# First version of a hand-synchronised, five-engine cross-attention kernel with residual and layer norm: setup, per-batch loop and drain

A Trainium2 kernel in raw Bass, reviewed for correctness before it was run.

## The reference

~~~python
import numpy as np
import jax
import jax.numpy as jnp
def _softmax(x, axis=-1):
    return jax.nn.softmax(x, axis=axis)
def _gelu(x):
    return jax.nn.gelu(x, approximate=True)
def _silu(x):
    return jax.nn.silu(x)
def _sigmoid(x):
    return jax.nn.sigmoid(x)
def _layernorm(x, axis=-1, eps=1e-05):
    m = jnp.mean(x, axis=axis, keepdims=True)
    v = jnp.var(x, axis=axis, keepdims=True)
    return (x - m) / jnp.sqrt(v + eps)
def _scatter_add(tgt, idx, src, axis=0):
    return tgt.at[idx].add(src)
def _segment_sum(src, seg, n):
    return jax.ops.segment_sum(src, seg, n)
kernel_name = 'mk_xattn_seq_d1_seqx_r4_1e6724'
def setup_inputs(seed: int=0):
    np.random.seed(seed)
    _w = jnp.asarray
    def _rec_inputs():
        import jax
        import jax.numpy as jnp
        _rk = jax.random.key(seed)
        x = 7.22e-05 + 1 * jax.random.normal(jax.random.fold_in(_rk, 1), (4, 1024, 256), jnp.float32)
        _lenS = 1024 - jax.random.randint(jax.random.fold_in(_rk, 7), (4,), 0, max(1, 1024 // 4) + 1, jnp.int32)
        _lenS2 = 77 - jax.random.randint(jax.random.fold_in(_rk, 8), (4,), 0, max(1, 77 // 4) + 1, jnp.int32)
        _ctx_1024P = jax.random.normal(jax.random.fold_in(_rk, 11), (4, 16, 256), jnp.float32)
        _ctx_1024c = jax.random.dirichlet(jax.random.fold_in(_rk, 511), 0.3 * jnp.ones((16,), jnp.float32), (4, 77))
        _ctx_1024t = jnp.einsum('bsk,bkd->bsd', _ctx_1024c, _ctx_1024P)
        _ctx_1024t = _ctx_1024t * jax.lax.rsqrt(jnp.mean(jnp.square(_ctx_1024t)) + 1e-12) * 0.953939
        ctx_1024 = 4.13588e-05 + 0.999923 * (_ctx_1024t + 0.3 * jax.random.normal(jax.random.fold_in(_rk, 611), (4, 77, 256), jnp.float32))
        _validS = jnp.arange(1024)[None, :] < _lenS[:, None]
        _validS2 = jnp.arange(77)[None, :] < _lenS2[:, None]
        _causal = jnp.tril(jnp.ones((1024, 1024), dtype=bool))
        mask_BxSxS2_ik1 = jnp.where(jnp.broadcast_to(_validS2[:, None, :], (4, 1024, 77)), 1, 0).astype(jnp.int32)
        return (x, ctx_1024, mask_BxSxS2_ik1)
    x, ctx_1024, mask_BxSxS2_ik1 = _rec_inputs()
    def _L0_xattn_setup():
        import jax, jax.numpy as jnp
        import numpy as np
        D_MODEL = 256
        N_HEAD = 16
        D_K = D_MODEL // N_HEAD
        LN_EPS = 1e-05
        def _split_heads(x, W):
            B, S, _ = x.shape
            y = jnp.einsum('bsd,ed->bse', x, W)
            return y.reshape(B, S, N_HEAD, D_K).transpose(0, 2, 1, 3)
        key = jax.random.key(seed)
        ks = jax.random.split(key, 9)
        B, S = (4, 512)
        scale = 1.0 / np.sqrt(D_MODEL)
        return {'query': jax.random.normal(ks[0], (B, S, D_MODEL), jnp.float32), 'key': jax.random.normal(ks[1], (B, S, D_MODEL), jnp.float32), 'value': jax.random.normal(ks[2], (B, S, D_MODEL), jnp.float32), 'mask': jax.random.randint(ks[3], (B, S, S), 0, 2, jnp.int32), 'W_Q': jax.random.normal(ks[4], (D_MODEL, D_MODEL), jnp.float32) * scale, 'W_K': jax.random.normal(ks[5], (D_MODEL, D_MODEL), jnp.float32) * scale, 'W_V': jax.random.normal(ks[6], (D_MODEL, D_MODEL), jnp.float32) * scale, 'W_O': jax.random.normal(ks[7], (D_MODEL, D_MODEL), jnp.float32) * scale, 'gamma': jnp.ones((D_MODEL,), jnp.float32), 'beta': jnp.zeros((D_MODEL,), jnp.float32)}
    _L0_xattn_all = _L0_xattn_setup()
    _L0_xattn_in = {k: v for k, v in _L0_xattn_all.items() if k in ('W_Q', 'W_K', 'W_V', 'W_O', 'gamma', 'beta')}
    del _L0_xattn_all
    return {'x': x, 'ctx_1024': ctx_1024, 'mask_BxSxS2_ik1': mask_BxSxS2_ik1, 'L0_xattn_W_Q': _L0_xattn_in['W_Q'], 'L0_xattn_W_K': _L0_xattn_in['W_K'], 'L0_xattn_W_V': _L0_xattn_in['W_V'], 'L0_xattn_W_O': _L0_xattn_in['W_O'], 'L0_xattn_gamma': _L0_xattn_in['gamma'], 'L0_xattn_beta': _L0_xattn_in['beta']}
def reference(x, ctx_1024, mask_BxSxS2_ik1, L0_xattn_W_Q, L0_xattn_W_K, L0_xattn_W_V, L0_xattn_W_O, L0_xattn_gamma, L0_xattn_beta):
    import jax
    import jax.numpy as jnp
    def _L0_xattn_ref(query, key, value, mask, W_Q, W_K, W_V, W_O, gamma, beta):
        import jax, jax.numpy as jnp
        import numpy as np
        D_MODEL = 256
        N_HEAD = 16
        D_K = D_MODEL // N_HEAD
        LN_EPS = 1e-05
        def _split_heads(x, W):
            B, S, _ = x.shape
            y = jnp.einsum('bsd,ed->bse', x, W)
            return y.reshape(B, S, N_HEAD, D_K).transpose(0, 2, 1, 3)
        residual = query
        B, S, _ = query.shape
        q = _split_heads(query, W_Q)
        k = _split_heads(key, W_K)
        v = _split_heads(value, W_V)
        scores = jnp.einsum('bhqd,bhkd->bhqk', q, k) / np.sqrt(D_K)
        scores = jnp.where(mask[:, None, :, :] == 1, jnp.float32(-1000000000.0), scores)
        p = jax.nn.softmax(scores, axis=-1)
        ctx = jnp.einsum('bhqk,bhkd->bhqd', p, v)
        concat = ctx.transpose(0, 2, 1, 3).reshape(B, S, D_MODEL)
        out = jnp.einsum('bsd,ed->bse', concat, W_O) + residual
        mu = jnp.mean(out, axis=-1, keepdims=True)
        var = jnp.mean((out - mu) ** 2, axis=-1, keepdims=True)
        return (out - mu) * jax.lax.rsqrt(var + LN_EPS) * gamma + beta
    x = _L0_xattn_ref(x, ctx_1024, ctx_1024, mask_BxSxS2_ik1, L0_xattn_W_Q, L0_xattn_W_K, L0_xattn_W_V, L0_xattn_W_O, L0_xattn_gamma, L0_xattn_beta)
    return x
_drawn_inputs = setup_inputs
def setup_inputs(seed=0):
    import zlib
    import numpy as np
    out = dict(_drawn_inputs(seed))
    spreads = {'L0_xattn_gamma': (1.0, 0.2), 'L0_xattn_beta': (0.0, 0.1)}
    factors = {}
    for name, (base, spread) in spreads.items():
        noise = np.random.default_rng([zlib.crc32(name.encode()), seed]).standard_normal(out[name].shape)
        drawn = base * np.exp(spread * noise) if base else spread * noise
        out[name] = jnp.asarray(drawn.astype(out[name].dtype))
    for name, factor in factors.items():
        out[name] = (out[name] * factor).astype(out[name].dtype)
    return out
~~~

## The kernel

A first version; none has passed the check yet.

The kernel computes 16-head cross-attention over 77 keys, then the output projection, residual and layer norm, on eight blocks of 512 queries, with every semaphore written by hand. Queries and keys are split into fp16 high and low parts and stacked with mask rows and a negated-max row, so that one matmul yields masked, max-shifted scores. A ones column in V yields the softmax denominator. Setup prepares weights, keys, values and the first two query blocks. A loop over batches then overlaps the scores of block n with the maxima of n+1, the preparation of n+2 and the output of n-1.

~~~python
from contextlib import ExitStack
import concourse.bass as bass
from concourse import mybir
F32 = mybir.dt.float32
F16 = mybir.dt.float16
I32 = mybir.dt.int32
ALU = mybir.AluOpType
ACT = mybir.ActivationFunctionType
AX = mybir.AxisListType
P = 128
BATCH = 4
SEQ = 1024
D = 256
HEADS = 16
DK = D // HEADS
KEYS = 77
EPS = 1e-5
BLOCK = 512
BLOCKS = BATCH * SEQ // BLOCK
TILES = BLOCK // P
HALVES = D // P
PAIRS = HEADS // 2
STEPS = PAIRS
QROWS = 3 * DK
MASK_ROW = QROWS
MAX_ROW = MASK_ROW + KEYS
KROWS = MAX_ROW + 1
BIG = 32768.0
GROUPS = [(0, 6), (6, 12), (12, 16)]
UNITS = len(GROUPS) * TILES
UNITS_AT = [2, 2, 3, 3, 2, 0, 0, 0]
UNIT_START = [sum(UNITS_AT[:s]) for s in range(STEPS)]
RLOADS = 4
KSCALE = 1.0 / float(DK) ** 0.5
def cross_attention(nc, x, ctx_in, mask, w_q, w_k, w_v, w_o, gamma, beta, out):
    stack = ExitStack()
    with stack:
        def sb(name, shape, dt=F32):
            return stack.enter_context(nc.sbuf_tensor(name, shape, dt))
        def ps(name, shape, dt=F32):
            return stack.enter_context(nc.psum_tensor(name, shape, dt))
        def sem(name):
            return stack.enter_context(nc.semaphore(name))
        q_scratch = [nc.dram_tensor(f"q_scratch{i}", [2, D, BLOCK], F16, kind="Internal").ap() for i in range(2)]
        k_scratch = nc.dram_tensor("k_scratch", [2, D, BATCH, KEYS], F16, kind="Internal").ap()
        x_all = sb("x_all", [P, BLOCKS * TILES, D])
        mask_all = sb("mask_all", [P, BLOCKS * TILES, KEYS], I32)
        w_in = [sb(f"w_in{i}", [P, HALVES, D]) for i in range(4)]
        w_t = [sb(f"w_t{i}", [P, HALVES, D]) for i in range(4)]
        ctx_sb = sb("ctx_sb", [KEYS, BATCH, D])
        ctx_t = sb("ctx_t", [P, HALVES, BATCH * KEYS])
        k16 = sb("k16", [P, 2, HALVES, BATCH * KEYS], F16)
        kb_all = sb("kb_all", [QROWS, BATCH, HEADS, KEYS], F16)
        kb_scores = sb("kb_scores", [KROWS, HEADS, KEYS], F16)
        kb_max = sb("kb_max", [KROWS, HEADS, KEYS], F16)
        kb_tail = sb("kb_tail", [KEYS + 1, HEADS, KEYS], F16)
        v_all = sb("v_all", [P, BATCH, HEADS, 32])
        v_now = sb("v_now", [P, HEADS, 32])
        ident = sb("ident", [P, P])
        ident16 = sb("ident16", [P, P], F16)
        gamma_sb = sb("gamma_sb", [P, D])
        beta_sb = sb("beta_sb", [P, D])
        minus_half = sb("minus_half", [P, TILES])
        mask_eq = sb("mask_eq", [P, TILES, KEYS])
        all_masked = sb("all_masked", [P, TILES])
        not_full = sb("not_full", [P, TILES])
        not_full_big = sb("not_full_big", [P, TILES])
        mask16 = sb("mask16", [P, TILES, KEYS], F16)
        mask_t = [sb(f"mask_t{i}", [KEYS, BLOCK], F16) for i in range(2)]
        xs = sb("xs", [P, TILES, D])
        x_t = sb("x_t", [P, HALVES, BLOCK])
        q16 = sb("q16", [P, 2, HALVES, BLOCK], F16)
        R = [sb(f"R{i}", [KROWS, HEADS, BLOCK], F16) for i in range(2)]
        neg_max = sb("neg_max", [P, TILES, HEADS])
        neg_max_t = sb("neg_max_t", [HEADS, BLOCK], F16)
        probs = sb("probs", [P, PAIRS, 2, BLOCK])
        ctx_q = sb("ctx_q", [P, 2, BLOCK // 32, 32])
        rden = sb("rden", [P, 2, BLOCK // 32])
        ctx_n = sb("ctx_n", [P, HALVES, BLOCK // 32, 32])
        ctx_e = [sb(f"ctx_e{i}", [P, HALVES, BLOCK]) for i in range(2)]
        y = [sb(f"y{i}", [P, TILES, D]) for i in range(2)]
        bn = sb("bn", [P, TILES, 6])
        mean_var = sb("mean_var", [P, TILES, 2])
        var_eps = sb("var_eps", [P, TILES])
        rstd = sb("rstd", [P, TILES])
        scores_ps = [ps(f"scores_ps{i}", [P, 2, BLOCK]) for i in range(2)]
        max_ps = [ps(f"max_ps{i}", [P, BLOCK]) for i in range(2)]
        pv_ps = ps("pv_ps", [P, BLOCK])
        work_ps = ps("work_ps", [P, BLOCK])
        work16 = work_ps[:, :].bitcast(F16)
        s_w = [sem(f"s_w{i}") for i in range(4)]
        s_ctx = sem("s_ctx")
        s_gb = sem("s_gb")
        s_x = [sem(f"s_x{i}") for i in range(BLOCKS)]
        s_mask = [sem(f"s_mask{i}") for i in range(2)]
        s_ident = sem("s_ident")
        s_zero = sem("s_zero")
        s_setup = sem("s_setup")
        w_t_done, w_t_ready = sem("w_t_done"), sem("w_t_ready")
        c_t_done, c_t_ready = sem("c_t_done"), sem("c_t_ready")
        k_done, k_high, k_low = sem("k_done"), sem("k_high"), sem("k_low")
        v_done, v_ready, v_ones = sem("v_done"), sem("v_ready"), sem("v_ones")
        s_k_out = sem("s_k_out")
        s_kb = sem("s_kb")
        tail_ready, s_tail = sem("tail_ready"), sem("s_tail")
        kb_scores_ready, kb_max_ready, v_now_ready = sem("kb_scores_ready"), sem("kb_max_ready"), sem("v_now_ready")
        eq_ready, full_ready, not_full_ready, mask16_ready = sem("eq_ready"), sem("full_ready"), sem("not_full_ready"), sem("mask16_ready")
        xs_ready = sem("xs_ready")
        mask_t_done, mask_t_ready = sem("mask_t_done"), sem("mask_t_ready")
        x_t_done, x_t_ready = sem("x_t_done"), sem("x_t_ready")
        q_done, q_high, q_low = sem("q_done"), sem("q_high"), sem("q_low")
        s_q_out = sem("s_q_out")
        s_R = [[sem(f"s_R{i}_{g}") for g in range(len(GROUPS))] for i in range(2)]
        max_done, max_reduced = sem("max_done"), sem("max_reduced")
        nm_done, nm_ready, s_nm = sem("nm_done"), sem("nm_ready"), sem("s_nm")
        scores_done, exp_done = sem("scores_done"), sem("exp_done")
        pv_done, pv_turned = sem("pv_done"), sem("pv_turned")
        rden_ready, ctx_normed, ctx_e_ready = sem("rden_ready"), sem("ctx_normed"), sem("ctx_e_ready")
        out_done, out_ready = sem("out_done"), sem("out_ready")
        y_ready, bn_ready, mv_ready, ve_ready, rstd_ready = sem("y_ready"), sem("bn_ready"), sem("mv_ready"), sem("ve_ready"), sem("rstd_ready")
        y_normed, y_gamma, y_beta = sem("y_normed"), sem("y_gamma"), sem("y_beta")
        s_store = [sem(f"s_store{i}") for i in range(2)]
        x_rows = x.rearrange("b (t p) d -> p (b t) d", p=P)
        mask_rows = mask.rearrange("b (t p) k -> p (b t) k", p=P)
        out_rows = out.rearrange("b (t p) d -> p (b t) d", p=P)
        block = stack.enter_context(nc.Block())
        def batches(eng, body):
            body(0, True, False)
            with eng.Fori(1, BATCH - 1) as b:
                body(b, False, False)
            body(BATCH - 1, False, True)
        def store_q(sp, m, par, b):
            sp.wait_ge(q_high, HALVES * (m + 1))
            sp.wait_ge(q_low, HALVES * (m + 1))
            if not isinstance(b, int) or b > 0:
                for g in range(len(GROUPS)):
                    sp.wait_ge(s_R[par][g], 16 * RLOADS * b)
            sp.dma_start(q_scratch[par].rearrange("l (t p) q -> p l t q", p=P), q16[:, :, :, :]).then_inc(s_q_out, 16)
            sp.wait_ge(s_q_out, 16 * (m + 1))
            sp.wait_ge(mask_t_ready, m + 1)
        def load_R(sp, m, par, b, g):
            lo, hi = GROUPS[g]
            for r, part in enumerate((0, 0, 1)):
                sp.dma_start(R[par][r * DK:(r + 1) * DK, lo:hi, :],
                             q_scratch[par][part, lo * DK:hi * DK, :].rearrange("(h d) q -> d h q", d=DK)
                             ).then_inc(s_R[par][g], 16)
            sp.dma_start(R[par][MASK_ROW:MAX_ROW, lo:hi, :],
                         mask_t[par][:, :].unsqueeze(1).to_broadcast([KEYS, hi - lo, BLOCK])).then_inc(s_R[par][g], 16)
        def store_out(sp, m, par, b):
            sp.wait_ge(y_beta, m + 1)
            dst = out_rows[:, bass.ds(m * TILES, TILES), :]
            sp.dma_start(dst, y[par][:, :, :]).then_inc(s_store[par], 16)
        @block.sync
        def _(sp):
            sp.dma_start(ctx_sb[:, :, :], ctx_in.rearrange("b k d -> k b d")).then_inc(s_ctx, 16)
            for i, w in enumerate((w_k, w_q)):
                sp.dma_start(w_in[i][:, :, :], w.rearrange("(t p) d -> p t d", p=P)).then_inc(s_w[i], 16)
            sp.dma_start(mask_all[:, 0:2 * TILES, :], mask_rows[:, 0:2 * TILES, :]).then_inc(s_mask[0], 16)
            for m in range(2):
                sp.dma_start(x_all[:, m * TILES:(m + 1) * TILES, :],
                             x_rows[:, m * TILES:(m + 1) * TILES, :]).then_inc(s_x[m], 16)
            for i, w in ((2, w_v), (3, w_o)):
                sp.dma_start(w_in[i][:, :, :], w.rearrange("(t p) d -> p t d", p=P)).then_inc(s_w[i], 16)
            sp.dma_start(mask_all[:, 2 * TILES:, :], mask_rows[:, 2 * TILES:, :]).then_inc(s_mask[1], 16)
            sp.wait_ge(tail_ready, 3)
            for kb in (kb_max, kb_scores):
                sp.dma_start(kb[MASK_ROW:KROWS, :, :], kb_tail[:, :, :]).then_inc(s_tail, 16)
            sp.wait_ge(k_high, HALVES)
            sp.wait_ge(k_low, HALVES)
            sp.dma_start(k_scratch.rearrange("l (t p) b k -> p l t (b k)", p=P), k16[:, :, :, :]).then_inc(s_k_out, 16)
            sp.wait_ge(s_k_out, 16)
            for r, part in enumerate((0, 1, 0)):
                for b in range(BATCH):
                    sp.dma_start(kb_all[r * DK:(r + 1) * DK, b, :, :],
                                 k_scratch[part, :, b, :].rearrange("(h d) k -> d h k", d=DK)).then_inc(s_kb, 16)
            for m in range(2):
                store_q(sp, m, m, 0)
                for g in range(len(GROUPS)):
                    load_R(sp, m, m, 0, g)
            for m in range(2, BLOCKS):
                sp.dma_start(x_all[:, m * TILES:(m + 1) * TILES, :],
                             x_rows[:, m * TILES:(m + 1) * TILES, :]).then_inc(s_x[m], 16)
            sp.dma_start(gamma_sb[:, :], gamma.rearrange("(a d) -> a d", a=1).to_broadcast([P, D])).then_inc(s_gb, 16)
            sp.dma_start(beta_sb[:, :], beta.rearrange("(a d) -> a d", a=1).to_broadcast([P, D])).then_inc(s_gb, 16)
            def body(b, first, last):
                for h in range(2):
                    n = 2 * b + h
                    if not first:
                        store_out(sp, n - 2, h, b - 1)
                    if not last:
                        store_q(sp, n + 2, h, b + 1)
                        for g in range(len(GROUPS)):
                            sp.wait_ge(scores_done, PAIRS * n + GROUPS[g][1] // 2)
                            load_R(sp, n + 2, h, b + 1, g)
            batches(sp, body)
            for h in range(2):
                store_out(sp, BLOCKS - 2 + h, h, BATCH - 1)
            for h in range(2):
                sp.wait_ge(s_store[h], 16 * BATCH)
        def pool_xs(pool, m, static):
            if static is not None:
                pool.wait_ge(s_x[static], 16)
            pool.wait_ge(not_full_ready, 2 * (m + 1))
            if static != 0:
                pool.wait_ge(x_t_done, HALVES * m)
            nc.gpsimd.tensor_tensor(xs[:, :, :], x_all[:, bass.ds(m * TILES, TILES), :],
                                    not_full[:, :].unsqueeze(2).to_broadcast([P, TILES, D]),
                                    ALU.mult).then_inc(xs_ready, 1)
        def pool_residual(pool, m, par):
            pool.wait_ge(out_ready, 2 * (m + 1))
            nc.gpsimd.tensor_tensor(y[par][:, :, :], y[par][:, :, :], x_all[:, bass.ds(m * TILES, TILES), :],
                                    ALU.add).then_inc(y_ready, 1)
        def pool_norm(pool, m, t):
            v, u = t // 2, t % 2
            pool.wait_ge(rden_ready, 4 * m + t + 1)
            if not (isinstance(m, int) and m == 0):
                pool.wait_ge(ctx_e_ready, 2 * (m - 1) + v + 1)
            nc.gpsimd.tensor_tensor(ctx_n[:, v, :, u * DK:(u + 1) * DK], ctx_q[:, t % 2, :, 0:DK],
                                    rden[:, t % 2, :].unsqueeze(2).to_broadcast([P, BLOCK // 32, DK]),
                                    ALU.mult).then_inc(ctx_normed, 1)
        def pool_rstd(pool, m):
            pool.wait_ge(ve_ready, m + 1)
            nc.gpsimd.tensor_tensor(rstd[:, :], var_eps[:, :], minus_half[:, :], ALU.pow).then_inc(rstd_ready, 1)
        def pool_gamma(pool, m, par):
            pool.wait_ge(y_normed, m + 1)
            nc.gpsimd.tensor_tensor(y[par][:, :, :], y[par][:, :, :],
                                    gamma_sb[:, :].unsqueeze(1).to_broadcast([P, TILES, D]),
                                    ALU.mult).then_inc(y_gamma, 1)
            pool.wait_ge(y_gamma, m + 1)
            nc.gpsimd.tensor_tensor(y[par][:, :, :], y[par][:, :, :],
                                    beta_sb[:, :].unsqueeze(1).to_broadcast([P, TILES, D]),
                                    ALU.add).then_inc(y_beta, 1)
        @block.gpsimd
        def _(pool):
            pool.memset(ident[:, :], 0.0).then_inc(s_ident, 1)
            pool.wait_ge(s_ident, 1)
            pool.affine_select(out=ident[:, :], in_=ident[:, :], compare_op=ALU.not_equal, fill=1.0,
                               base=0, pattern=[[-1, P]], channel_multiplier=1).then_inc(s_ident, 1)
            pool.wait_ge(s_ident, 2)
            pool.tensor_copy(ident16[:, :], ident[:, :]).then_inc(s_ident, 1)
            pool.memset(minus_half[:, :], -0.5).then_inc(s_setup, 1)
            pool.memset(v_all[:, :, :, :], 0.0).then_inc(s_zero, 1)
            pool.wait_ge(s_zero, 1)
            pool.memset(v_all[0:KEYS, :, :, DK:DK + 1], 1.0).then_inc(v_ones, 1)
            for m in range(2):
                pool_xs(pool, m, m)
            def body(b, first, last):
                for h in range(2):
                    n = 2 * b + h
                    if first:
                        pool.wait_ge(s_x[n + 2], 16)
                    if first and h == 1:
                        for m in range(4, BLOCKS):
                            pool.wait_ge(s_x[m], 16)
                        pool.wait_ge(s_gb, 32)
                    if not last:
                        pool_xs(pool, n + 2, None)
                    if not first:
                        pool_residual(pool, n - 2, h)
                    if not (first and h == 0):
                        pool_norm(pool, n - 1, 2)
                        pool_norm(pool, n - 1, 3)
                    if not first:
                        pool_rstd(pool, n - 2)
                        pool_gamma(pool, n - 2, h)
                    pool_norm(pool, n, 0)
                    pool_norm(pool, n, 1)
            batches(pool, body)
            n = BLOCKS
            pool_residual(pool, n - 2, 0)
            pool_norm(pool, n - 1, 2)
            pool_norm(pool, n - 1, 3)
            pool_rstd(pool, n - 2)
            pool_gamma(pool, n - 2, 0)
            pool_residual(pool, n - 1, 1)
            pool_rstd(pool, n - 1)
            pool_gamma(pool, n - 1, 1)
        def act_mask_t(act, m, par, b):
            act.wait_ge(mask_t_done, m + 1)
            if not isinstance(b, int) or b > 0:
                for g in range(len(GROUPS)):
                    act.wait_ge(s_R[par][g], 16 * RLOADS * b)
            nc.scalar.activation(mask_t[par][:, :], work16[0:KEYS, 0:BLOCK], ACT.Copy).then_inc(mask_t_ready, 1)
        def act_x_t(act, m, t):
            act.wait_ge(x_t_done, HALVES * m + t + 1)
            if not (isinstance(m, int) and m == 0):
                act.wait_ge(q_done, HALVES * m)
            nc.scalar.activation(x_t[:, t, :], work_ps[:, :], ACT.Copy).then_inc(x_t_ready, 1)
        def act_q_high(act, m, e):
            act.wait_ge(q_done, HALVES * m + e + 1)
            if not (isinstance(m, int) and m == 0):
                act.wait_ge(s_q_out, 16 * m)
            nc.scalar.activation(q16[:, 0, e, :], work_ps[:, :], ACT.Copy).then_inc(q_high, 1)
        def act_nm(act, m, par):
            act.wait_ge(nm_done, m + 1)
            nc.scalar.activation(neg_max_t[:, :], work_ps[0:HEADS, :], ACT.Copy).then_inc(nm_ready, 1)
            act.wait_ge(nm_ready, m + 1)
            if not (isinstance(m, int) and m < 2):
                act.wait_ge(scores_done, PAIRS * (m - 1))
            act.dma_start(R[par][MAX_ROW:KROWS, :, :], neg_max_t[:, :]).then_inc(s_nm, 16)
            act.wait_ge(s_nm, 16 * (m + 1))
        def act_out(act, m, par, b, half):
            act.wait_ge(out_done, 2 * m + half + 1)
            if not isinstance(b, int) or b > 0:
                act.wait_ge(s_store[par], 16 * b)
            nc.scalar.activation(y[par][:, 2 * half:2 * half + 2, :], work_ps[:, :], ACT.Copy).then_inc(out_ready, 1)
        @block.scalar
        def _(act):
            for i in range(2):
                act.wait_ge(w_t_done, i + 1)
                nc.scalar.activation(w_t[i][:, :, :], scores_ps[i // 2][:, i % 2, :], ACT.Copy).then_inc(w_t_ready, 1)
            for e in range(HALVES):
                act.wait_ge(k_done, e + 1)
                nc.scalar.activation(k16[:, 0, e, :], (pv_ps, work_ps)[e][:, 0:BATCH * KEYS], ACT.Copy,
                                     scale=KSCALE).then_inc(k_high, 1)
            for i in range(2, 4):
                act.wait_ge(w_t_done, i + 1)
                nc.scalar.activation(w_t[i][:, :, :], scores_ps[i // 2][:, i % 2, :], ACT.Copy).then_inc(w_t_ready, 1)
            for m in range(2):
                act_mask_t(act, m, m, 0)
                for t in range(HALVES):
                    act_x_t(act, m, t)
                for t in range(HALVES):
                    act_q_high(act, m, t)
            for b in range(BATCH):
                act.wait_ge(v_done, b + 1)
                act.wait_ge(v_ones, 1)
                nc.scalar.activation(v_all[0:KEYS, b, :, 0:DK],
                                     scores_ps[b // 2][0:KEYS, b % 2, 0:D].rearrange("k (h d) -> k h d", d=DK),
                                     ACT.Copy).then_inc(v_ready, 1)
            act_nm(act, 0, 0)
            def body(b, first, last):
                for h in range(2):
                    n = 2 * b + h
                    for s in range(STEPS):
                        act.wait_ge(scores_done, PAIRS * n + s + 1)
                        if not (first and h == 0):
                            act.wait_ge(pv_done, 4 * (n - 1) + 2 * (s // 4) + 2)
                        nc.scalar.activation(probs[0:KEYS, s, :, :], scores_ps[s % 2][0:KEYS, :, :],
                                             ACT.Exp).then_inc(exp_done, 1)
                        if not last:
                            if s == 1:
                                act_mask_t(act, n + 2, h, b + 1)
                            if s in (2, 3):
                                act_x_t(act, n + 2, s - 2)
                            if s in (4, 5):
                                act_q_high(act, n + 2, s - 4)
                        if s == 6 and not (last and h == 1):
                            act_nm(act, n + 1, 1 - h)
                        if s in (6, 7) and not (first and h == 0):
                            act_out(act, n - 1, 1 - h, b - 1 if h == 0 else b, s - 6)
            batches(act, body)
            for half in range(2):
                act_out(act, BLOCKS - 1, 1, BATCH - 1, half)
        def dve_mask(dve, m, part):
            if part is not None:
                dve.wait_ge(s_mask[part], 16)
            if not (isinstance(m, int) and m == 0):
                dve.wait_ge(mask_t_done, m)
                dve.wait_ge(xs_ready, m)
                dve.wait_ge(mask16_ready, m)
            nc.vector.tensor_scalar(mask_eq[:, :, :], mask_all[:, bass.ds(m * TILES, TILES), :], 1.0, None,
                                    ALU.is_equal).then_inc(eq_ready, 1)
            dve.wait_ge(eq_ready, m + 1)
            nc.vector.tensor_reduce(all_masked[:, :], mask_eq[:, :, :], AX.X, ALU.min).then_inc(full_ready, 1)
            dve.wait_ge(full_ready, m + 1)
            nc.vector.tensor_scalar(not_full_big[:, :], all_masked[:, :], -BIG, BIG, ALU.mult, ALU.add).then_inc(not_full_ready, 1)
            nc.vector.tensor_scalar(not_full[:, :], all_masked[:, :], -1.0, 1.0, ALU.mult, ALU.add).then_inc(not_full_ready, 1)
            dve.wait_ge(not_full_ready, 2 * (m + 1))
            nc.vector.tensor_tensor(mask16[:, :, :], mask_eq[:, :, :],
                                    not_full_big[:, :].unsqueeze(2).to_broadcast([P, TILES, KEYS]),
                                    ALU.mult).then_inc(mask16_ready, 1)
        def dve_q_low(dve, m, e):
            dve.wait_ge(q_high, HALVES * m + e + 1)
            nc.vector.tensor_tensor(q16[:, 1, e, :], work_ps[:, :], q16[:, 0, e, :], ALU.subtract).then_inc(q_low, 1)
        def dve_max(dve, m, u):
            (lo, hi), t = GROUPS[u // TILES], u % TILES
            dve.wait_ge(max_done, UNITS * m + u + 1)
            if u == 0 and not (isinstance(m, int) and m == 0):
                dve.wait_ge(nm_done, m)
            nc.vector.tensor_reduce(neg_max[:, t, lo:hi],
                                    max_ps[u % 2][:, 0:(hi - lo) * KEYS].rearrange("p (h k) -> p h k", k=KEYS),
                                    AX.X, ALU.max, negate=True).then_inc(max_reduced, 1)
        def dve_turn(dve, m, t):
            dve.wait_ge(pv_done, 4 * m + t + 1)
            if not (isinstance(m, int) and m == 0 and t < 2):
                dve.wait_ge(ctx_normed, 4 * m + t - 1)
            nc.vector.transpose(ctx_q[:, t % 2, :, :], pv_ps[:, :]).then_inc(pv_turned, 1)
            dve.wait_ge(pv_turned, 4 * m + t + 1)
            nc.vector.reciprocal(rden[:, t % 2, :], ctx_q[:, t % 2, :, DK]).then_inc(rden_ready, 1)
        def dve_ctx_e(dve, m, v, par):
            dve.wait_ge(ctx_normed, 4 * m + 2 * v + 2)
            if not (isinstance(m, int) and m < 2):
                dve.wait_ge(out_done, 2 * (m - 1))
            nc.vector.transpose(ctx_e[par][:, v, :], ctx_n[:, v, :, :]).then_inc(ctx_e_ready, 1)
        def dve_stats(dve, m, par):
            dve.wait_ge(y_ready, m + 1)
            for t in range(TILES):
                nc.vector.bn_stats(bn[:, t, :], y[par][:, t, :]).then_inc(bn_ready, 1)
            for t in range(TILES):
                dve.wait_ge(bn_ready, TILES * m + t + 1)
                nc.vector.bn_aggr(mean_var[:, t, :], bn[:, t, :]).then_inc(mv_ready, 1)
            dve.wait_ge(mv_ready, TILES * (m + 1))
            nc.vector.tensor_scalar(var_eps[:, :], mean_var[:, :, 1], EPS, None, ALU.add).then_inc(ve_ready, 1)
        def dve_apply(dve, m, par):
            dve.wait_ge(rstd_ready, m + 1)
            for t in range(TILES):
                last = nc.vector.tensor_scalar(y[par][:, t, :], y[par][:, t, :], mean_var[:, t, 0:1], rstd[:, t:t + 1],
                                               ALU.subtract, ALU.mult)
            last.then_inc(y_normed, 1)
        @block.vector
        def _(dve):
            dve_mask(dve, 0, 0)
            dve_mask(dve, 1, 0)
            for t in range(HALVES):
                dve.wait_ge(c_t_done, t + 1)
                nc.vector.tensor_copy(ctx_t[:, t, :], max_ps[t][:, 0:BATCH * KEYS]).then_inc(c_t_ready, 1)
            nc.vector.memset(kb_tail[:, :, :], 1.0).then_inc(tail_ready, 1)
            dve.wait_ge(s_ident, 3)
            dve.wait_ge(tail_ready, 1)
            nc.vector.tensor_scalar(kb_tail[0:KEYS, 0, :], ident[0:KEYS, 0:KEYS], -BIG, None, ALU.mult).then_inc(tail_ready, 1)
            dve.wait_ge(tail_ready, 2)
            nc.vector.tensor_copy(kb_tail[0:KEYS, 1:HEADS, :],
                                  kb_tail[0:KEYS, 0, :].unsqueeze(1).to_broadcast([KEYS, HEADS - 1, KEYS])
                                  ).then_inc(tail_ready, 1)
            for e in range(HALVES):
                dve.wait_ge(k_high, e + 1)
                nc.vector.scalar_tensor_tensor(out=k16[:, 1, e, :], in0=(pv_ps, work_ps)[e][:, 0:BATCH * KEYS],
                                               scalar=KSCALE, in1=k16[:, 0, e, :],
                                               op0=ALU.mult, op1=ALU.subtract).then_inc(k_low, 1)
            for s in range(PAIRS):
                nc.vector.memset(probs[64:P, s, :, :], 0.0).then_inc(s_zero, 1)
            for m in range(2):
                for e in range(HALVES):
                    dve_q_low(dve, m, e)
            dve.wait_ge(s_kb, 16 * 3 * BATCH)
            dve.wait_ge(s_tail, 32)
            nc.vector.tensor_copy(kb_max[0:QROWS, :, :], kb_all[:, 0, :, :]).then_inc(kb_max_ready, 1)
            for u in range(UNITS):
                dve_max(dve, 0, u)
            def body(b, first, last):
                for h in range(2):
                    n = 2 * b + h
                    if h == 0:
                        if not first:
                            dve.wait_ge(scores_done, PAIRS * n)
                        nc.vector.tensor_copy(kb_scores[0:QROWS, :, :], kb_all[:, bass.ds(b, 1), :, :].rearrange("p a h k -> p (a h) k")
                                              ).then_inc(kb_scores_ready, 1)
                    elif not last:
                        dve.wait_ge(max_done, UNITS * (n + 1))
                        nc.vector.tensor_copy(kb_max[0:QROWS, :, :], kb_all[:, bass.ds(b + 1, 1), :, :].rearrange("p a h k -> p (a h) k")
                                              ).then_inc(kb_max_ready, 1)
                    if first and h == 0:
                        dve.wait_ge(s_mask[1], 16)
                    if not last:
                        dve_mask(dve, n + 2, None)
                    for s in range(STEPS):
                        if not (last and h == 1):
                            for u in range(UNITS_AT[s]):
                                dve_max(dve, n + 1, UNIT_START[s] + u)
                        if not (first and h == 0):
                            if s in (1, 2):
                                dve_turn(dve, n - 1, s + 1)
                            if s == 3:
                                dve_ctx_e(dve, n - 1, 1, 1 - h)
                        if s == 3 and h == 0:
                            if not first:
                                dve.wait_ge(pv_done, 4 * n)
                            else:
                                dve.wait_ge(v_ready, BATCH)
                            nc.vector.tensor_copy(v_now[:, :, :], v_all[:, bass.ds(b, 1), :, :].rearrange("p a h k -> p (a h) k")
                                                  ).then_inc(v_now_ready, 1)
                        if s == 3 and not first:
                            dve_stats(dve, n - 2, h)
                        if s in (4, 5) and not last:
                            dve_q_low(dve, n + 2, s - 4)
                        if s == 5 and not first:
                            dve_apply(dve, n - 2, h)
                        if s in (6, 7):
                            dve_turn(dve, n, s - 6)
                        if s == 7:
                            dve_ctx_e(dve, n, 0, h)
            batches(dve, body)
            n = BLOCKS
            dve_turn(dve, n - 1, 2)
            dve_turn(dve, n - 1, 3)
            dve_ctx_e(dve, n - 1, 1, 1)
            dve_stats(dve, n - 2, 0)
            dve_apply(dve, n - 2, 0)
            dve_stats(dve, n - 1, 1)
            dve_apply(dve, n - 1, 1)
        def pe_scores(pe, m, s, par, b):
            if s == 0:
                pe.wait_ge(kb_scores_ready, b + 1)
                pe.wait_ge(s_nm, 16 * (m + 1))
            if not (isinstance(m, int) and m == 0 and s < 2):
                pe.wait_ge(exp_done, PAIRS * m + s - 1)
            for i in range(2):
                last = nc.tensor.matmul(scores_ps[s % 2][0:KEYS, i, :], kb_scores[:, 2 * s + i, :], R[par][:, 2 * s + i, :],
                                        start=True, stop=True)
            last.then_inc(scores_done, 1)
        def pe_max(pe, m, u, par, b):
            (lo, hi), t = GROUPS[u // TILES], u % TILES
            if u == 0:
                pe.wait_ge(kb_max_ready, b + 1)
            if t == 0:
                pe.wait_ge(s_R[par][u // TILES], 16 * RLOADS * (b + 1))
            if not (isinstance(m, int) and m == 0 and u < 2):
                pe.wait_ge(max_reduced, UNITS * m + u - 1)
            for i in range(hi - lo):
                last = nc.tensor.matmul(max_ps[u % 2][:, i * KEYS:(i + 1) * KEYS],
                                        R[par][0:MAX_ROW, lo + i, t * P:(t + 1) * P], kb_max[0:MAX_ROW, lo + i, :],
                                        start=True, stop=True)
            last.then_inc(max_done, 1)
        def pe_nm(pe, m):
            pe.wait_ge(max_reduced, UNITS * (m + 1))
            for t in range(TILES):
                last = nc.tensor.transpose(work_ps[0:HEADS, t * P:(t + 1) * P], neg_max[:, t, :], ident[:, :])
            last.then_inc(nm_done, 1)
        def pe_pv(pe, m, t, batches_ready):
            v, u = t // 2, t % 2
            if t == 0:
                pe.wait_ge(v_now_ready, batches_ready)
            pe.wait_ge(exp_done, PAIRS * m + 4 * (v + 1))
            if not (isinstance(m, int) and m == 0 and t == 0):
                pe.wait_ge(pv_turned, 4 * m + t)
            for j in range(4):
                last = nc.tensor.matmul(pv_ps[32 * j:32 * (j + 1), :], v_now[:, 8 * v + 2 * j + u, :],
                                        probs[:, 4 * v + j, u, :], start=True, stop=True)
            last.then_inc(pv_done, 1)
        def pe_mask_t(pe, m):
            pe.wait_ge(mask16_ready, m + 1)
            for t in range(TILES):
                last = nc.tensor.transpose(work16[0:KEYS, t * P:(t + 1) * P], mask16[:, t, :], ident16[:, :])
            last.then_inc(mask_t_done, 1)
        def pe_x_t(pe, m, d):
            if d == 0:
                pe.wait_ge(xs_ready, m + 1)
            for t in range(TILES):
                last = nc.tensor.transpose(work_ps[:, t * P:(t + 1) * P], xs[:, t, d * P:(d + 1) * P], ident[:, :])
            last.then_inc(x_t_done, 1)
        def pe_q(pe, m, e):
            pe.wait_ge(x_t_ready, HALVES * (m + 1))
            for t in range(HALVES):
                last = nc.tensor.matmul(work_ps[:, :], w_t[1][:, t, e * P:(e + 1) * P], x_t[:, t, :],
                                        start=(t == 0), stop=(t == HALVES - 1))
            last.then_inc(q_done, 1)
        def pe_out(pe, m, par, half):
            if half == 0:
                pe.wait_ge(ctx_e_ready, HALVES * (m + 1))
            for i in range(2):
                q0 = (2 * half + i) * P
                for v in range(HALVES):
                    last = nc.tensor.matmul(work_ps[:, i * D:(i + 1) * D], ctx_e[par][:, v, q0:q0 + P], w_t[3][:, v, :],
                                            start=(v == 0), stop=(v == HALVES - 1))
            last.then_inc(out_done, 1)
        @block.tensor
        def _(pe):
            pe.wait_ge(s_ident, 3)
            def turn_weight(i):
                pe.wait_ge(s_w[i], 16)
                for t in range(HALVES):
                    for e in range(HALVES):
                        last = nc.tensor.transpose(scores_ps[i // 2][:, i % 2, t * D + e * P:t * D + (e + 1) * P],
                                                   w_in[i][:, e, t * P:(t + 1) * P], ident[:, :])
                last.then_inc(w_t_done, 1)
            pe.wait_ge(s_ctx, 16)
            for t in range(HALVES):
                for b in range(BATCH):
                    last = nc.tensor.transpose(max_ps[t][:, b * KEYS:(b + 1) * KEYS], ctx_sb[:, b, t * P:(t + 1) * P],
                                               ident[0:KEYS, 0:KEYS])
                last.then_inc(c_t_done, 1)
            turn_weight(0)
            turn_weight(1)
            pe.wait_ge(c_t_ready, HALVES)
            pe.wait_ge(w_t_ready, 1)
            for e in range(HALVES):
                for t in range(HALVES):
                    last = nc.tensor.matmul((pv_ps, work_ps)[e][:, 0:BATCH * KEYS], w_t[0][:, t, e * P:(e + 1) * P],
                                            ctx_t[:, t, :], start=(t == 0), stop=(t == HALVES - 1))
                last.then_inc(k_done, 1)
            turn_weight(2)
            turn_weight(3)
            for m in range(2):
                if m == 0:
                    pe.wait_ge(k_low, HALVES)
                else:
                    pe.wait_ge(q_low, HALVES * m)
                pe_mask_t(pe, m)
                pe.wait_ge(mask_t_ready, m + 1)
                pe_x_t(pe, m, 0)
                pe.wait_ge(x_t_ready, HALVES * m + 1)
                pe_x_t(pe, m, 1)
                if m == 0:
                    pe.wait_ge(w_t_ready, 2)
                pe_q(pe, m, 0)
                pe.wait_ge(q_low, HALVES * m + 1)
                pe_q(pe, m, 1)
            pe.wait_ge(w_t_ready, 4)
            for b in range(BATCH):
                for t in range(HALVES):
                    last = nc.tensor.matmul(scores_ps[b // 2][0:KEYS, b % 2, 0:D], ctx_t[:, t, b * KEYS:(b + 1) * KEYS],
                                            w_t[2][:, t, :], start=(t == 0), stop=(t == HALVES - 1))
                last.then_inc(v_done, 1)
            for u in range(UNITS):
                pe_max(pe, 0, u, 0, 0)
            pe.wait_ge(q_low, 2 * HALVES)
            pe_nm(pe, 0)
            pe.wait_ge(v_ready, BATCH)
            pe.wait_ge(s_zero, 1 + PAIRS)
            def body(b, first, last):
                for h in range(2):
                    n = 2 * b + h
                    for s in range(STEPS):
                        pe_scores(pe, n, s, h, b)
                        if not (last and h == 1):
                            for u in range(UNITS_AT[s]):
                                pe_max(pe, n + 1, UNIT_START[s] + u, 1 - h, b + h)
                        if s in (1, 2) and not (first and h == 0):
                            pe_pv(pe, n - 1, s + 1, b + h)
                        if s in (5, 6):
                            pe_pv(pe, n, s - 5, b + 1)
                        if not last:
                            if s == 1:
                                if first:
                                    pe.wait_ge(nm_ready, n + 1)
                                else:
                                    pe.wait_ge(out_ready, 2 * (n - 1))
                                pe_mask_t(pe, n + 2)
                            if s == 2:
                                pe.wait_ge(mask_t_ready, n + 3)
                                pe_x_t(pe, n + 2, 0)
                            if s == 3:
                                pe.wait_ge(x_t_ready, HALVES * (n + 2) + 1)
                                pe_x_t(pe, n + 2, 1)
                            if s == 4:
                                pe_q(pe, n + 2, 0)
                            if s == 5:
                                pe.wait_ge(q_low, HALVES * (n + 2) + 1)
                                pe_q(pe, n + 2, 1)
                        if s == 6 and not (last and h == 1):
                            if not last:
                                pe.wait_ge(q_low, HALVES * (n + 3))
                            else:
                                pe.wait_ge(out_ready, 2 * (n - 1))
                            pe_nm(pe, n + 1)
                        if s in (6, 7) and not (first and h == 0):
                            if s == 6 and not (last and h == 1):
                                pe.wait_ge(nm_ready, n + 2)
                            elif s == 6:
                                pe.wait_ge(out_ready, 2 * (n - 1))
                            else:
                                pe.wait_ge(out_ready, 2 * (n - 1) + 1)
                            pe_out(pe, n - 1, 1 - h, s - 6)
            batches(pe, body)
            n = BLOCKS
            pe_pv(pe, n - 1, 2, BATCH)
            pe_pv(pe, n - 1, 3, BATCH)
            for half in range(2):
                pe.wait_ge(out_ready, 2 * (n - 1) + half)
                pe_out(pe, n - 1, 1, half)
_INS = ['x', 'ctx_1024', 'mask_BxSxS2_ik1', 'L0_xattn_W_Q', 'L0_xattn_W_K', 'L0_xattn_W_V', 'L0_xattn_W_O',
        'L0_xattn_gamma', 'L0_xattn_beta']
def kernel(**inputs):
    import numpy as np
    import concourse.bacc as bacc
    from concourse.bass_utils import run_bass_kernel_spmd
    nc = bacc.Bacc("TRN2", target_bir_lowering=False, num_devices=1)
    arrays, args = {}, []
    for name in _INS:
        a = np.ascontiguousarray(inputs[name])
        arrays[f"in_{name}"] = a
        args.append(nc.dram_tensor(f"in_{name}", a.shape, mybir.dt.from_np(a.dtype), kind="ExternalInput").ap())
    out = nc.dram_tensor("out", (BATCH, SEQ, D), F32, kind="ExternalOutput").ap()
    cross_attention(nc, *args, out)
    return run_bass_kernel_spmd(nc, [arrays], core_ids=[0]).results[0]["out"]
~~~

## The check

The check is the build for the chip, then a run in the instruction-level simulator with its race detector on. The run must end, and the outputs must be finite and agree with the reference within bounds. The ways it can end:

A. it passes
B. a data race: two accesses to the same memory (SBUF, PSUM or DRAM) that nothing orders, a PSUM bank conflict among them
C. a semaphore race: a wait that different increments can meet, or an increment or clear that is not ordered with a wait and can change what the wait sees
D. deadlock or hang: instructions wait on each other for ever, whether the build finds the cycle, the simulator stops, or the run times out
E. NaN or inf turns up in an output or on the way
F. wrong values: finite, but they differ from the reference by more than the check allows
G. a read of memory that was never written or still holds another tile's data, or an access out of bounds
H. the build refuses the kernel: no space, an operand or instruction that the hardware rules do not allow, or a check of the builder such as low-precision accumulation
I. the chip stops the program with an error

## The review, before the run

**Setup order between VectorE and TensorE (least trusted)**

The VectorE stream opens with `dve_mask(dve, 0, 0)` and `dve_mask(dve, 1, 0)`. Only after both does it copy the context transposes with `.then_inc(c_t_ready, 1)`.

For m = 1 the guard `if not (isinstance(m, int) and m == 0)` is true. VectorE therefore executes `dve.wait_ge(mask_t_done, m)` with the value 1, to protect the single `mask16` and `mask_eq` buffers.

`mask_t_done` has one producer, `last.then_inc(mask_t_done, 1)` in `pe_mask_t`. TensorE reaches `pe_mask_t(pe, 0)` only after these steps, in order:
1. The context transposes, `turn_weight(0)` and `turn_weight(1)`.
2. `pe.wait_ge(c_t_ready, HALVES)`, which needs 2.
3. The K matmuls, `turn_weight(2)` and `turn_weight(3)`.
4. `pe.wait_ge(k_low, HALVES)`, which needs 2.

Both `c_t_ready` and `k_low` are raised only by VectorE, after the second `dve_mask`. With numbers:
- VectorE stops with `mask_t_done` = 0, wanting 1.
- TensorE stops with `c_t_ready` = 0, wanting 2.
- ScalarE copies two weights and stops at `k_done` = 0.
- GpSimd finishes `pool_xs` for block 0, then stops at `not_full_ready` = 2, wanting 4.
- Sync issues its first loads and stops at `tail_ready` = 0, wanting 3.

No engine has another path forward, and timing cannot break the cycle. Block 1's mask belongs after the `k_low` loop, since TensorE can then run `pe_mask_t(0)`.

**What runs before that point**

- `ident`: GpSimd chains it through `s_ident` 1, 2, 3, and TensorE waits for 3. Safe.
- `max_ps`, `scores_ps[0]`: TensorE writes separate banks. ScalarE reads bank 0 after `w_t_done` 1 while TensorE writes bank 1. No conflict.
- `mask_all`: block 0 lies inside the first load, covered by `s_mask[0]`. The second load covers other columns.
- `xs`: waits on `s_x[0]` and `not_full_ready` 2, both raised in order. Safe.
- `s_zero`: GpSimd waits for 1, yet VectorE also raises it eight times. VectorE has already waited on `xs_ready`, which follows GpSimd's wait, so the meaning is unambiguous here. Moving block 1's mask below the `probs` memsets would lose that order.

**Steady state, supposing setup were repaired**

- At body n, `dve_mask(n+2)` wants `mask_t_done` n+2, which body n-1 or setup supplies. The same guard is harmless there.
- `UNITS_AT` sums to 12, equal to `UNITS`. `scores_done` rises by 8 per block, `pv_done` by 4 and `out_done` by 2, which matches the waits.
- `s_R[par][g]` receives four DMAs of 16 per batch. Readers want `64*(b+1)`, the full total.
- `work_ps` is shared by mask, x, q, max and output. Each new TensorE write follows a wait on the evacuation before it (`mask_t_ready`, `x_t_ready`, `q_low`, `nm_ready`, `out_ready`).

**Space and operands**

- SBUF sums to about 206,300 bytes per partition. The Trainium skill's SBUF page leaves about 208 KiB (212,992), so it fits narrowly. PSUM uses all eight banks. There are about 79 semaphores.
- Matmul outputs stay within 512 fp32 columns; the widest max group is 6 × 77 = 462. fp16 transposes write an fp16 view.
- The build risk is rank mismatch. `R[par][MAX_ROW:KROWS, :, :]` is [1,16,512], loaded from a [16,512] tile. Several activations write a 3-D output from a 2-D input. Element counts agree.

**Values and initialisation**

- -32768 is exact in fp16, and its product with 32768 is about -1.07e9, so masked exponentials vanish.
- Fully masked rows zero both q and mask, giving the uniform softmax of the reference.
- The fp16 rounding of the max cancels between numerator and denominator.
- `probs` rows 77 to 127 and the unused part of `v_all` are zeroed before use.

Chances: A 2%, B 3%, C 2%, D 84%, E 1%, F 1%, G 1%, H 5%, I 1%.

Forecast: D.

## The result

The version deadlocked.

~~~text
DeadlockException: Deadlock detected!
simulate(): machine quiescent with 15 timeline(s) still parked — deadlock:
  core 0 I-1708: parked on SemWait { wait: SyncWait { sync_type: semaphore, id: 122, ant_name: Some("c_t_ready"), wait_mode: sem_ge_imm, wait_value: Some(2), wait_reg: None }, receive_overhead_ns: 12 }
  core 0 I-305: parked on SemWait { wait: SyncWait { sync_type: semaphore, id: 138, ant_name: Some("not_full_ready"), wait_mode: sem_ge_imm, wait_value: Some(4), wait_reg: None }, receive_overhead_ns: 8 }
  core 0 I-542: parked on SemWait { wait: SyncWait { sync_type: semaphore, id: 123, ant_name: Some("k_done"), wait_mode: sem_ge_imm, wait_value: Some(1), wait_reg: None }, receive_overhead_ns: 8 }
  core 0 I-544: parked on DeviceAcquire { device: Engine { engine: Activation, component: WAIT_STAGE }, role: OTHER, parts: DeviceParts { mask: 65535, mode: 0 } }
  core 0 I-546: parked on DeviceAcquire { device: Engine { engine: Activation, component: WAIT_STAGE }, role: OTHER, parts: DeviceParts { mask: 65535, mode: 0 } }
  core 0 I-548: parked on DeviceAcquire { device: Engine { engine: Activation, component: WAIT_STAGE }, role: OTHER, parts: DeviceParts { mask: 65535, mode: 0 } }
  core 0 I-550: parked on DeviceAcquire { device: Engine { engine: Activation, component: WAIT_STAGE }, role: OTHER, parts: DeviceParts { mask: 65535, mode: 0 } }
  core 0 I-552: parked on DeviceAcquire { device: Engine { engine: Activation, component: WAIT_STAGE }, role: OTHER, parts: DeviceParts { mask: 65535, mode: 0 } }
  core 0 I-554: parked on DeviceAcquire { device: Engine { engine: Activation, component: WAIT_STAGE }, role: OTHER, parts: DeviceParts { mask: 65535, mode: 0 } }
  core 0 I-556: parked on DeviceAcquire { device: Engine { engine: Activation, component: WAIT_STAGE }, role: OTHER, parts: DeviceParts { mask: 65535, mode: 0 } }
  core 0 I-558: parked on DeviceAcquire { device: Engine { engine: Activation, component: WAIT_STAGE }, role: OTHER, parts: DeviceParts { mask: 65535, mode: 0 } }
  core 0 I-62: parked on SemWait { wait: SyncWait { sync_type: semaphore, id: 131, ant_name: Some("tail_ready"), wait_mode: sem_ge_imm, wait_value: Some(3), wait_reg: None }, receive_overhead_ns: 0 }
  core 0 I-976: parked on SemWait { wait: SyncWait { sync_type: semaphore, id: 141, ant_name: Some("mask_t_done"), wait_mode: sem_ge_imm, wait_value: Some(1), wait_reg: None }, receive_overhead_ns: 11 }
  Core 0: PE waits for DVE, DVE waits for PE.
  The program has branches, so an instruction said to be still to come may never run.
[cut]
~~~

## The repair

A later version passed the same check. Against the failing version:

~~~diff
--- before.py
+++ after.py
@@ -219,7 +219,7 @@
                                     rden[:, t % 2, :].unsqueeze(2).to_broadcast([P, BLOCK // 32, DK]),
                                     ALU.mult).then_inc(ctx_normed, 1)
         def pool_rstd(pool, m):
-            pool.wait_ge(ve_ready, m + 1)
+            pool.wait_ge(ve_ready, 2 * (m + 1))
             nc.gpsimd.tensor_tensor(rstd[:, :], var_eps[:, :], minus_half[:, :], ALU.pow).then_inc(rstd_ready, 1)
         def pool_gamma(pool, m, par):
             pool.wait_ge(y_normed, m + 1)
@@ -396,12 +396,17 @@
         def dve_stats(dve, m, par):
             dve.wait_ge(y_ready, m + 1)
             for t in range(TILES):
+                if t > 0:
+                    dve.wait_ge(bn_ready, TILES * m + t)
                 nc.vector.bn_stats(bn[:, t, :], y[par][:, t, :]).then_inc(bn_ready, 1)
-            for t in range(TILES):
-                dve.wait_ge(bn_ready, TILES * m + t + 1)
-                nc.vector.bn_aggr(mean_var[:, t, :], bn[:, t, :]).then_inc(mv_ready, 1)
+                if t > 0:
+                    nc.vector.bn_aggr(mean_var[:, t - 1, :], bn[:, t - 1, :]).then_inc(mv_ready, 1)
+            dve.wait_ge(bn_ready, TILES * (m + 1))
+            dve.wait_ge(mv_ready, TILES * (m + 1) - 1)
+            nc.vector.tensor_scalar(var_eps[:, 0:TILES - 1], mean_var[:, 0:TILES - 1, 1], EPS, None, ALU.add).then_inc(ve_ready, 1)
+            nc.vector.bn_aggr(mean_var[:, TILES - 1, :], bn[:, TILES - 1, :]).then_inc(mv_ready, 1)
             dve.wait_ge(mv_ready, TILES * (m + 1))
-            nc.vector.tensor_scalar(var_eps[:, :], mean_var[:, :, 1], EPS, None, ALU.add).then_inc(ve_ready, 1)
+            nc.vector.tensor_scalar(var_eps[:, TILES - 1:TILES], mean_var[:, TILES - 1:TILES, 1], EPS, None, ALU.add).then_inc(ve_ready, 1)
         def dve_apply(dve, m, par):
             dve.wait_ge(rstd_ready, m + 1)
             for t in range(TILES):
@@ -411,7 +416,6 @@
         @block.vector
         def _(dve):
             dve_mask(dve, 0, 0)
-            dve_mask(dve, 1, 0)
             for t in range(HALVES):
                 dve.wait_ge(c_t_done, t + 1)
                 nc.vector.tensor_copy(ctx_t[:, t, :], max_ps[t][:, 0:BATCH * KEYS]).then_inc(c_t_ready, 1)
@@ -428,6 +432,7 @@
                 nc.vector.scalar_tensor_tensor(out=k16[:, 1, e, :], in0=(pv_ps, work_ps)[e][:, 0:BATCH * KEYS],
                                                scalar=KSCALE, in1=k16[:, 0, e, :],
                                                op0=ALU.mult, op1=ALU.subtract).then_inc(k_low, 1)
+            dve_mask(dve, 1, 0)
             for s in range(PAIRS):
                 nc.vector.memset(probs[64:P, s, :, :], 0.0).then_inc(s_zero, 1)
             for m in range(2):
~~~

## Which parts matter

Each of these was run through the same check:

- only the part of the repair at lines 414 to 414 (from `dve_mask(dve, 1, 0)`) of the failing version: failed with a semaphore race ("SemaphoreRace: DVE (I-987) increments semaphore 117:s_zero from 1 to 2 and is not ordered after Pool (I-299)'s wait for it >= 1, which can be met by Pool (I-297) (incremented it to 1) and also by this update: on hardware the wait may pass after either.")
- the repair without its part at lines 222 to 222 (from `pool.wait_ge(ve_ready, m + 1)`) of the failing version: failed with a data race ("RaceCondition: Single-core race (core 0) / WRITE(var_eps) without proper synchronization with prior op READ(var_eps) which is Pool instruction #26, but this WRITE is only synchronized with Pool instructions through #25. / Prior Instruction I-393 :  PL TensorTensor wait:S[ve_ready]>=R[Pool_tmp_360] out=[dt.float32@rstd_set:[[4, 128], [1, 4]]] in=[dt.float32@var_eps_set:[[4, 128], [1, 4]], dt.float32@minus_half_set:[[4, 128], [1, 4]]] op=AluOpType.pow  update:S[rstd_ready]++1")
- the repair without its part at lines 431 to 431 (from `for s in range(PAIRS):`) of the failing version: failed with a semaphore race ("SemaphoreRace: DVE (I-987) increments semaphore 117:s_zero from 1 to 2 and is not ordered after Pool (I-299)'s wait for it >= 1, which can be met by Pool (I-297) (incremented it to 1) and also by this update: on hardware the wait may pass after either.")
- only the part of the repair at lines 222 to 222 (from `pool.wait_ge(ve_ready, m + 1)`) of the failing version: deadlocked, as before
- only the part of the repair at lines 399 to 404 (from `nc.vector.bn_stats(bn[:, t, :], y[par][:, t, :]).then_inc(bn_ready, 1)`) of the failing version: deadlocked, as before
- only the part of the repair at lines 431 to 431 (from `for s in range(PAIRS):`) of the failing version: deadlocked, as before

## Why

**The fault**

The fault is the position of one call. `dve_mask(dve, 1, 0)` stands at line 414, directly after `dve_mask(dve, 0, 0)` and before the loop that copies `ctx_t` with `.then_inc(c_t_ready, 1)`. For m = 1 the guard `if not (isinstance(m, int) and m == 0):` is true, so VectorE executes `dve.wait_ge(mask_t_done, m)` with the value 1.

VectorE, in code order: the mask of block 0, the wait for `mask_t_done` >= 1, the `c_t_ready` increments, `kb_tail`, the `k_low` increments.

TensorE, in code order: the context transposes, `turn_weight(0)`, `turn_weight(1)`, `pe.wait_ge(c_t_ready, HALVES)`, the K matmuls, `turn_weight(2)`, `turn_weight(3)`, `pe.wait_ge(k_low, HALVES)`, and only then `pe_mask_t(pe, 0)`. That last call makes the first increment of `mask_t_done`, which nothing but `pe_mask_t` raises.

VectorE's wait precedes its `c_t_ready` increments, and TensorE's wait for `c_t_ready` precedes its first `mask_t_done` increment. Each engine holds what the other needs. The message shows this pair: `c_t_ready` parked at 2, `mask_t_done` parked at 1, and "PE waits for DVE, DVE waits for PE."

The other parked waits follow from it:
- `k_done` at 1 is ScalarE. The K matmuls come after TensorE's stop.
- `not_full_ready` at 4 is `pool_xs` for block 1. Block 0 gave 2, and block 1's two increments come after VectorE's stop.
- `tail_ready` at 3 is Sync. All three increments come after VectorE's stop.
- The `DeviceAcquire` lines name the Activation engine's wait stage, so they queue behind ScalarE's stop.

**The repair**

The call is deleted at 414 and put back at 431, after the `k_low` loop and before the `probs` memsets. All of its waits remain. By then VectorE has raised `c_t_ready` to 2 and `k_low` to 2, so TensorE can run `pe_mask_t(pe, 0)` and meet the wait. This cures the fault and silences nothing.

The runs of parts agree:
- Only the insertion at 431 deadlocks as before, because the early call is still there.
- Only the deletion at 414 passes the old stop. VectorE reaches the memset that raises `s_zero` from 1 to 2, and that instruction comes after the waits for `k_high`. It then fails with a semaphore race.
- The full repair without 431 fails with the same race.

The race shows the call's second role. Its `dve.wait_ge(xs_ready, m)` orders VectorE after GpSimd's `pool.wait_ge(s_zero, 1)`, since `pool_xs` of block 0 follows that wait in GpSimd's stream. Without the call in front of the memsets, nothing orders their `s_zero` increments after that wait.

By the code, deletion alone would also leave `pe_mask_t(pe, 1)` without its `mask16_ready` of 2. That stall was not run to.

**The other lines**

The changes at 399 to 404 and at 222 do not touch the cycle: each alone deadlocks as before. They belong together. The new `dve_stats` raises `ve_ready` twice per block, so `pool_rstd` must wait for `2 * (m + 1)`. Leaving 222 out of the repair gives the data race on `var_eps`.

No run has 414 and 431 without the other two parts. Whether the old `dve_stats` would have passed is not settled, nor is the reason for its change.

## On a chip

It would do harm: the two waits stand in the instruction streams, and neither can be met whatever the timing. The Trainium skill's page "Debugging Trainium Hangs" lists unsatisfiable semaphore waits as a cause of kernel hangs, ending in a runtime timeout; no chip run is shown.

## The review in hindsight

The review was right. The deciding step was to evaluate the guard for m = 1 and then ask where the single producer of `mask_t_done` stands in TensorE's stream: "TensorE reaches `pe_mask_t(pe, 0)` only after these steps, in order". Its list of stopped engines matches the message: `mask_t_done` at 1, `c_t_ready` at 2, `k_done`, `not_full_ready` wanting 4, and `tail_ready` wanting 3.

It also placed the repair where it went, after the `k_low` loop. It warned that "Moving block 1's mask below the `probs` memsets would lose that order". The runs that deleted the call without putting it back in front of the memsets failed on exactly that `s_zero` order.

Its small doubt about build refusal over operand ranks is closed for this version, since the program reached the simulator. It did not discuss `dve_stats`, but no run shows a fault in this version's `dve_stats`.

## What to carry to other kernels

When a helper skips its reuse waits only for trip 0, evaluate those waits for trip 1 at every place in the prologue that calls it. Find the producer of each awaited semaphore in the other engine's stream, and list what that engine must receive before it gets there. Before moving or deleting such a call, check which later increments were ordered only through its waits. When a stage starts to raise a semaphore twice per trip, recount every wait on it in the same edit.
